# A change to a kernel

A Trainium2 kernel in raw Bass. Each change is traced through the code before it is run; then its result is given, and at the end why.

## The inputs

From the reference program:

~~~python
kernel_name = 'mk_vit_tower_d1_tok_img768_r4_a71a41'
~~~

The reference program's inputs, by name, type and shape:

~~~text
x: float32 [32, 3, 96, 96]
L0_tok_W: float32 [192, 768]
L0_tok_b: float32 [192]
L0_attn_ln1_w: float32 [192]
L0_attn_ln1_b: float32 [192]
L0_attn_ln2_w: float32 [192]
L0_attn_ln2_b: float32 [192]
L0_attn_decay: float32 [192]
L0_attn_first: float32 [192]
L0_attn_Wk_a: float32 [192, 192]
L0_attn_Wv_a: float32 [192, 192]
L0_attn_Wr_a: float32 [192, 192]
L0_attn_Wo_a: float32 [192, 192]
L0_attn_Wk_f: float32 [768, 192]
L0_attn_Wv_f: float32 [192, 768]
L0_attn_Wr_f: float32 [192, 192]
L0_ffn_norm1_w: float32 [192]
L0_ffn_norm1_b: float32 [192]
L0_ffn_qkv_w: float32 [576, 192]
L0_ffn_qkv_b: float32 [576]
L0_ffn_proj_w: float32 [192, 192]
L0_ffn_proj_b: float32 [192]
L0_ffn_norm2_w: float32 [192]
L0_ffn_norm2_b: float32 [192]
L0_ffn_w_gate: float32 [192, 8]
L0_ffn_W1: float32 [8, 192, 768]
L0_ffn_b1: float32 [8, 768]
L0_ffn_W2: float32 [8, 768, 192]
L0_ffn_b2: float32 [8, 192]
~~~

## The kernel

This version passes the check below. Parts that the changes do not touch are left out, as marked.

~~~python
from contextlib import ExitStack
import concourse.bass as bass
from concourse import mybir
F32 = mybir.dt.float32
I32 = mybir.dt.int32
U32 = mybir.dt.uint32
ALU = mybir.AluOpType
ACT = mybir.ActivationFunctionType
AX = mybir.AxisListType
B, NT, C = 32, 36, 192
TOK = B * NT
PD = 768
KP = PD // 128
G = 4
GI = B // G
GT = GI * NT
T = 96
GTILES = GT // T
TILES = TOK // T
C1 = C - 128
HID = 768
HB = HID // 128
NH, HD = 12, 16
HS = 3
NS = NH // HS
E = 8
MT = (2 * TOK + E * 127) // 128
# ... lines 28 to 47 left out
VAT = {name: 2 * i for i, name in enumerate(CHAN)}
def schedule():
# ... lines 50 to 59 stand in the diff
        for p in pairs[1:]:
            out.append([("score", p), ("value", p - 1)])
        out.append([("value", pairs[-1])])
        return out
    def back(g):
        return [[("proj", g), ("stats", "g", g)], [("apply", "g", g), ("turn", "g", g), ("logits", g)]]
    def weave(*lists):
        out, n = [], max(len(x) for x in lists)
        at = [0] * len(lists)
        for i in range(n):
            for k, x in enumerate(lists):
                while at[k] < (i + 1) * len(x) / n:
                    out += x[at[k]]
                    at[k] += 1
# ... lines 74 to 81 stand in the diff
    s += weave(keys(3), attention(2) + back(2))
    s += weave(attention(3) + back(3))
    return s
WKV_PARTS = 7
def jobs_of(step):
    kind, x = step[0], step[-1]
    tiles = range(GTILES * x, GTILES * (x + 1))
    if kind == "tok":
        return [("tok", t) for t in tiles]
    if kind == "turn":
        return [("turn", step[1], x, b) for b in range(2)]
    if kind == "kvr":
# ... lines 94 to 101 stand in the diff
        return [("s", x), ("v", x)]
# ... lines 103 to 105 left out
        return [("proj", t) for t in tiles]
    if kind == "logits":
# ... lines 108 to 118 stand in the diff
    STEPS = schedule()
# ... lines 120 to 123 left out
    APPLIED = [s[1:] for s in STEPS if s[0] == "apply"]
    TURNED = [s[1:] for s in STEPS if s[0] == "turn"]
    assert LNS and len(set(JOBS)) == len(JOBS)
    ctx = ExitStack()
    with ctx:
        def sb(name, shape, dt=F32):
            return ctx.enter_context(nc.sbuf_tensor(name, shape, dt))
        def sem(name):
            return ctx.enter_context(nc.semaphore(name))
        ARENA = 2 * E * HID + E * HB * C
# ... lines 134 to 146 left out
        W2 = arena[:, 2 * E * HID:ARENA].rearrange("p (e n) -> p e n", e=E)
        patch = sb("patch", [128, G * KP * GT])
        XP = patch[:, :].rearrange("p (g k t) -> p g k t", g=G, k=KP)
        KE = [patch[:, i * GI * NH * NT:(i + 1) * GI * NH * NT] for i in range(2)]
        ffn = sb("ffn", [128, HB * GT + GTILES * C + 2 * HID])
        KF = ffn[:, 0:HB * GT].rearrange("p (m t) -> p m t", m=HB)
# ... lines 153 to 160 left out
        HTB = KVRW[:, :, :].rearrange("p b n -> p (b n)").rearrange("p (r b t) -> p r b t", r=2, b=2)
# ... lines 162 to 168 left out
        H = sb("h", [T, TILES, C])
        X = sb("x", [T, TILES, C])
        XH = sb("xh", [T, 2 * GTILES, C])
        HT = sb("ht", [128, 2, 2, GT])
        ST = sb("st", [T, TILES, 6])
        MV = sb("mv", [T, TILES, 2])
        VA = sb("va", [T, G, 2, GTILES])
        RS = sb("rs", [T, G, 2, GTILES])
        QT = sb("qt", [128, 2, 2, GT + 32])
        KT = sb("kt", [128, 2, 2, GT])
        HR = sb("hr", [128, 2, 2, 2 * HS * NT])
        VE = sb("ve", [108, 2, 2 * C])
        S = sb("s", [128, 2, NH * NT])
        MX = sb("mx", [128, 2, NH])
        SUM = sb("sum", [128, 2, NH])
        RI = sb("ri", [128, 2, NH])
        PT = sb("pt", [108, 2, 512])
        O = sb("o", [128, 2, C])
        OT = sb("ot", [128, 2, 2, GT])
        LG = sb("lg", [T, TILES, E])
# ... lines 189 to 194 left out
        patch_loaded = [sem(f"patch_loaded{g}") for g in range(G)]
# ... lines 196 to 201 left out
        wu_ready = sem("wu_ready")
# ... lines 203 to 248 stand in the diff
            eng.wait_ge(bank_full[b], n + 1)
# ... lines 250 to 256 stand in the diff
            a, n = CAT[name]
            return CO[0:rows, a:a + n]
# ... lines 259 to 264 stand in the diff
            def then(self, ins):
                self.n += 1
                ins.then_inc(self.s, 1)
            def settle(self):
                self.eng.wait_ge(self.s, self.n)
            def step(self, ins):
                self.then(ins)
                self.settle()
        def bc(ap, shape):
            return ap.to_broadcast(shape)
# ... lines 275 to 282 left out
        def group_tiles(g):
            return range(GTILES * g, GTILES * (g + 1))
# ... lines 285 to 289 left out
        NC2 = 2 * TILES
        ONEB = rcarve(NC2 * 128).rearrange("p (i b) -> p i b", b=128)
        RT = rcarve(NC2 * 2 * MT).rearrange("p (i a) -> p i a", a=2 * MT)
# ... lines 293 to 296 left out
        def qcarve(n, where="q"):
            whole = (QT if where == "q" else KT)[:, :, :, :].rearrange("p a b t -> p (a b t)")
            qat[where] += n
            assert qat[where] <= whole.shape[1]
            return whole[:, qat[where] - n:qat[where]]
# ... lines 302 to 309 left out
        def fcarve(n):
# ... lines 311 to 317 stand in the diff
        IG, IS, EJI = (fcarve(MT).bitcast(I32) for _ in range(3))
        HSB = [fcarve(HID) for _ in range(2)]
        HST = [fcarve(HID) for _ in range(2)]
        xh_dram = nc.dram_tensor("xh_scratch", [TOK, C], F32).ap()
        block = ctx.enter_context(nc.Block())
        @block.sync
        def _(sp):
            def load(name, dst, src):
                sp.dma_start(dst, src).then_inc(loaded[name], 16)
            load("tokw", TOKW, tokw)
            for g in range(G):
                sp.dma_start(XP[:, g], xp[:, g]).then_inc(patch_loaded[g], 16)
# ... lines 330 to 348 left out
            for n, (kind, g) in enumerate(APPLIED):
                if kind == "g":
# ... lines 351 to 357 stand in the diff
            sp.wait_ge(scattered, 16 * MT)
        @block.gpsimd
        def _(pool):
# ... lines 361 to 367 left out
            ch.settle()
# ... lines 369 to 375 stand in the diff
                    n = 2 if step[1] in "ab" else 1
                    pool.wait_ge(var_ready, nstat + 1)
                    src = VA[:, g, 0:n, :].rearrange("p a t -> p (a t)")
                    dst = RS[:, g, 0:n, :].rearrange("p a t -> p (a t)")
# ... lines 380 to 387 stand in the diff
                    pool.wait_ge(xb_ready, nxb + 1)
                    nxb += 1
# ... lines 390 to 415 stand in the diff
                        rows = 128 if b == 0 else C1
                        src = HTB[0:rows, gg % 2, b, 2 * NT * q:2 * NT * (q + 1)].rearrange("p (a t) -> p a t", a=2)
# ... lines 418 to 448 stand in the diff
        def _(act):
            ch = Chain(act, act_step)
# ... lines 451 to 457 stand in the diff
                if kind == "turn":
# ... lines 459 to 461 left out
                    for b in range(2):
                        rows = 128 if b == 0 else C1
                        job = ("turn", step[1], g, b)
                        ps = full(act, job)
# ... lines 466 to 474 stand in the diff
                        act.wait_ge(wu_ready, 1)
                    for w in range(3):
                        for b in range(2):
# ... lines 478 to 487 left out
                            elif w == 1:
                                ins = A(dst(V[c]), src, ACT.Identity)
# ... lines 490 to 498 stand in the diff
                        nexp += 1
                        if what == "p":
                            A(P3, P3, ACT.Exp).then_inc(exp_ready, 1)
                        elif what in ("e2f", "e2b"):
                            x = here(E2F if what == "e2f" else E2B)
                            A(x, x, ACT.Exp).then_inc(exp_ready, 1)
                        else:
# ... lines 506 to 520 stand in the diff
                        ps = full(act, ("rv", t))
                        A(TH[0:T, i, :], ps[0:T, 0:C], ACT.Tanh, scale=0.5).then_inc(th_ready, 1)
                if kind == "qk":
                    for n, dst in (("q", QT), ("k", KT)):
                        if n == "q" and g >= 2:
                            full(act, ("s", (g - 1) * GI // 2 - 1))
                        if n == "k" and g >= 2:
                            act.wait_ge(ke_ready, g - 1)
                        for b in range(2):
                            rows = 128 if b == 0 else C1
                            job = (n, g, b)
# ... lines 532 to 542 stand in the diff
                    job = ("pt", p)
                    ps = full(act, job)
# ... lines 545 to 552 stand in the diff
                    if q == 0 and gg >= 2:
                        full(act, ("proj", GTILES * (gg - 1) - 1))
                    for b in range(2):
                        rows = 128 if b == 0 else C1
# ... lines 557 to 580 stand in the diff
                for i in range(2):
# ... lines 582 to 595 stand in the diff
            TTR, TS, STT, CP, RED = dve.tensor_tensor, dve.tensor_scalar, dve.scalar_tensor_tensor, dve.tensor_copy, dve.tensor_reduce
# ... lines 597 to 603 left out
            dve.sem_inc(wu_ready, 1)
            dve.wait_ge(loaded["tokb"], 16)
            def tok(g):
                for t in group_tiles(g):
# ... lines 608 to 614 stand in the diff
                    ch.then(dve.bn_stats(ST[:, t, :], src[:, t, :]))
# ... lines 616 to 621 left out
                if kind in "ab":
# ... lines 623 to 625 left out
                    dve.sem_inc(var_ready, 1)
                else:
                    ins.then_inc(var_ready, 1)
            def apply(kind, g):
# ... lines 630 to 647 left out
                if kind in "ab":
# ... lines 649 to 651 left out
                    if kind == "b":
                        dve.sem_inc(xb_ready, 1)
# ... lines 654 to 658 left out
            def wkv(c, part):
# ... lines 660 to 662 left out
# ... lines 663 to 669 stand in the diff
# ... lines 670 to 701 left out
                if part == 6:
                    ch.step(STT(p[1], here(er), 1.0, p[0], ALU.add, ALU.mult))
                    ch.step(dve.reciprocal(p[0], p[1]))
                    TTR(dense(Z[c]), t1, p[0], ALU.mult).then_inc(z_ready, 1)
                    dve.wait_ge(z_ready, c + 1)
            def wo(g):
                for t in group_tiles(g):
# ... lines 709 to 716 stand in the diff
                    ps = full(dve, ("rv", t))
# ... lines 718 to 720 left out
# ... lines 721 to 730 stand in the diff
                ch.step(RED(MX[:, p % 2, :], ps, AX.X, ALU.max))
                if p >= 2:
# ... lines 733 to 756 stand in the diff
                for t in group_tiles(g):
# ... lines 758 to 769 stand in the diff
                for t in group_tiles(g):
                    ch.then(dve.max_index(TIX[:, t, :], TOP[:, t, :], LG[:, t, :]))
                ch.settle()
            for step in STEPS:
# ... lines 774 to 780 left out
                elif kind == "wkv":
# ... lines 782 to 789 stand in the diff
                    value(x)
# ... lines 791 to 798 left out
            dve.sem_inc(top_ready, 1)
# ... lines 800 to 826 left out
            ch.step(dve.tensor_tensor_scan(END[:, 0:E], const_("ones", T)[:, 0:E], TE8[:, 0:E], 0.0, ALU.mult, ALU.add))
# ... lines 828 to 834 stand in the diff
# ... lines 835 to 847 left out
            dve.sem_inc(table_ready, 1)
# ... lines 849 to 857 stand in the diff
# ... lines 858 to 860 left out
            dve.sem_inc(gm_ready, 1)
            dve.wait_ge(base_ready, G)
# ... lines 863 to 881 stand in the diff
                for i in range(2):
# ... lines 883 to 898 stand in the diff
            mm = pe.matmul
            def begin(job):
                b, n = PLACE[job]
                if n:
                    pe.wait_ge(bank_free[b], n)
                return banks[:, b, :]
            def end(ins, job):
                ins.then_inc(bank_full[PLACE[job][0]], 1)
# ... lines 907 to 923 left out
            for step in STEPS:
# ... lines 925 to 932 left out
                elif kind == "turn":
                    pe.wait_ge(xh_ready, APPLIED.index(step[1:]) + 1)
                    for b in range(2):
# ... lines 936 to 938 left out
                        for i in range(GTILES):
                            ins = pe.transpose(ps[0:rows, T * i:T * (i + 1)], XH[:, GTILES * (g % 2) + i, 128 * b:128 * b + rows], ident[0:T, 0:T])
# ... lines 941 to 947 stand in the diff
                            lo, n = C * w + 128 * b, 128 if b == 0 else C1
                            base = 0 if b == 0 else C1 * (g % 2)
                            end(over_channels(ps[base:base + n, 0:GT], h_(g, 0, GT), w_(KVRW, lo, lo + n), None), ("kvr", g, w, b))
                elif kind == "wo":
# ... lines 952 to 955 left out
                    for i, t in enumerate(group_tiles(g)):
                        ps = begin(("wo", t))
# ... lines 958 to 969 stand in the diff
                        over_channels(ps[0:T, 0:C], w_(RFW, 0, C), h_(g, T * i, T * (i + 1)), None)
                        if i == 0:
                            pe.wait_ge(kf_ready, HB * (nth + 1))
                        for m in range(HB):
                            ins = mm(ps[0:T, C:2 * C], KF[:, m, T * i:T * (i + 1)], VFW[:, m, :], start=(m == 0), stop=(m == HB - 1))
# ... lines 975 to 981 stand in the diff
                            rows = 128 if b == 0 else C1
                            lo = C * w + 128 * b
                            end(over_channels(ps[0:rows, 0:GT], h_(g, 0, GT, HTB), w_(QKVW, lo, lo + rows), None), (n, g, b))
# ... lines 985 to 991 stand in the diff
# ... lines 992 to 1002 left out
                elif kind == "value":
# ... lines 1004 to 1007 left out
                    for s in range(NS):
# ... lines 1009 to 1028 stand in the diff
                        o1 = OT[0:C1, g % 2, 1, T * i:T * (i + 1)]
# ... lines 1030 to 1036 stand in the diff
                    end(ins, ("lg", g))
# ... lines 1038 to 1040 left out
            end(mm(ps[0:T, T:2 * T], const_("ones", T), M12[:, :], start=True, stop=True), ("rank",))
# ... lines 1042 to 1101 stand in the diff
    n, kind, g = steps.index(step), step[1], step[2]
# ... lines 1103 to 1109 stand in the diff
    import numpy as np
# ... lines 1111 to 1142 left out
        "b2": np.tile(a["L0_ffn_b2"], (TILES, 1)),
# ... lines 1144 to 1153 left out
~~~

## The check

Each version is built for the chip and then run in the instruction-level simulator with its race detector on. The run must end, and the outputs must be finite and agree with the reference within bounds. A version can fail by a data race, a semaphore race, a deadlock, NaN or inf, wrong values, a read of memory that it has not written, or a refusal by the build. The simulator fills memory that was never written with NaN and refuses most reads of bytes that still belong to an earlier tile.

## Change 1, to the kernel above

~~~diff
--- before.py
+++ after.py
@@ -50,10 +50,10 @@
     def front(g):
         return [("tok", g), ("stats", "a", g), ("apply", "a", g), ("turn", "a", g), ("kvr", g)]
     def ffn(g):
-        return [[("wo", g), ("stats", "2", g)], [("apply", "2", g), ("turn", "2", g)], [("ff", g)],
+        return [[("wo", g), ("stats", "2", g)], [("apply", "2", g), ("turn", "2", g)], [("kf", g)], [("rv", g)],
                 [("stats", "b", g)]]
     def keys(g):
-        return [[("apply", "b", g)], [("turn", "b", g), ("qk", g)]]
+        return [[("apply", "b", g)], [("turn", "b", g), ("qk", g)], [("spread", g)]]
     def attention(g):
         pairs = range(GI // 2 * g, GI // 2 * (g + 1))
         out = [[("score", pairs[0])]]
@@ -74,8 +74,9 @@
         return out
     def wkv(c):
         return [[("wkv", c, i)] for i in range(WKV_PARTS)]
-    s = front(0) + front(1)
-    s += weave(wkv(0), [[x] for x in front(2) + front(3)])
+    (tok0, *ln0, kvr0), (tok1, *ln1, kvr1), (tok2, *ln2, kvr2), (tok3, *ln3, kvr3) = (front(g) for g in range(G))
+    s = [tok0, tok1] + ln0 + [tok2] + ln1 + [kvr0, tok3, kvr1]
+    s += weave(wkv(0), [[x] for x in ln2 + ln3[:-1] + [kvr2, ln3[-1], kvr3]])
     s += weave(wkv(1), ffn(0) + keys(0), ffn(1) + keys(1))
     s += weave(ffn(2), ffn(3), attention(0) + back(0))
     s += weave(keys(2), attention(1) + back(1))
@@ -94,8 +95,10 @@
         return [("kvr", x, w, b) for w in range(3) for b in range(2)]
     if kind == "wo":
         return [("wo", t) for t in tiles]
-    if kind == "ff":
-        return [("kf", x, m) for m in range(HB)] + [("rv", t) for t in tiles]
+    if kind == "kf":
+        return [("kf", x, m) for m in range(HB)]
+    if kind == "rv":
+        return [("rv", t) for t in tiles]
     if kind == "qk":
         return [(n, x, b) for n in ("q", "k") for b in range(2)]
     if kind == "score":
@@ -108,11 +111,15 @@
         return [("lg", x)]
     return []
 def moe_jobs():
-    out = [("rank",), ("gturn",)] + [("b2", t) for t in range(TILES)] + [("list",), ("xt", 0), ("h", 0, 0), ("h", 0, 1)]
+    out = [("rank",), ("gturn",), ("list",)] + [("b2", t) for t in range(TILES)]
+    out += [("xt", 0), ("xt", 1), ("h", 0, 0), ("h", 0, 1)]
     for j in range(MT):
+        out += [("ht", j, 0), ("ht", j, 1)]
         if j + 1 < MT:
-            out += [("xt", j + 1), ("h", j + 1, 0), ("h", j + 1, 1)]
-        out += [("ht", j, 0), ("ht", j, 1), ("y", j)]
+            out += [("h", j + 1, 0), ("h", j + 1, 1)]
+        if j + 2 < MT:
+            out.append(("xt", j + 2))
+        out.append(("y", j))
     return out
 def build(nc, xp, chan, const, tokw, tokb, kvrw, wow, kfw, rfw, vfw, qkvw, projw, projb, gatew,
           w1a, w1b, w2, b2, out):
@@ -203,46 +210,29 @@
         var_ready = sem("var_ready")
         rstd_ready = sem("rstd_ready")
         xh_ready = sem("xh_ready")
-        ht_ready = sem("ht_ready")
-        kvr_ready = sem("kvr_ready")
         diff_ready = sem("diff_ready")
         exp_ready = sem("exp_ready")
         z_ready = sem("z_ready")
-        x1_ready = sem("x1_ready")
         hx_ready = sem("hx_ready")
         kf_ready = sem("kf_ready")
         th_ready = sem("th_ready")
         h_ready = sem("h_ready")
         xb_ready = sem("xb_ready")
         xpb_ready = sem("xpb_ready")
-        qk_ready = sem("qk_ready")
         ke_ready = sem("ke_ready")
-        ve_ready = sem("ve_ready")
         hr_ready = sem("hr_ready")
-        sub_ready = sem("sub_ready")
         p_ready = sem("p_ready")
-        ri_ready = sem("ri_ready")
-        pt_ready = sem("pt_ready")
-        o_ready = sem("o_ready")
-        ot_ready = sem("ot_ready")
-        x2_ready = sem("x2_ready")
         base_ready = sem("base_ready")
         xh_stored = sem("xh_stored")
         top_ready = sem("top_ready")
         e2_ready = sem("e2_ready")
         mask_ready = sem("mask_ready")
         gf_ready = sem("gf_ready")
-        gft_ready = sem("gft_ready")
         gm_ready = sem("gm_ready")
         table_ready = sem("table_ready")
         index_ready = sem("index_ready")
-        out_ready = sem("out_ready")
         base_stored = sem("base_stored")
         gathered = sem("gathered")
-        xt_ready = sem("xt_ready")
-        hs_ready = sem("hs_ready")
-        hst_ready = sem("hst_ready")
-        yg_ready = sem("yg_ready")
         scattered = sem("scattered")
         def full(eng, job):
             b, n = PLACE[job]
@@ -250,7 +240,7 @@
             return banks[:, b, :]
         def freed(ins, job):
             ins.then_inc(bank_free[PLACE[job][0]], 1)
-        def after_freed(eng, job):
+        def taken(eng, job):
             b, n = PLACE[job]
             eng.wait_ge(bank_free[b], n + 1)
         def const_(name, rows=128):
@@ -259,6 +249,9 @@
         def chan_(name, b, lo=0, hi=None):
             a = VAT[name] + b
             return CH[lo:(128 if b == 0 else C1) if hi is None else hi, a:a + 1]
+        def turned_(eng, kind, g):
+            for b in range(2):
+                taken(eng, ("turn", kind, g, b))
         class Chain:
             def __init__(self, eng, s):
                 self.eng, self.s, self.n = eng, s, 0
@@ -311,7 +304,8 @@
             fat[0] += n
             assert fat[0] <= ffn.shape[1]
             return ffn[:, fat[0] - n:fat[0]]
-        XG, YG = ([qcarve(C, "k") for _ in range(2)] for _ in range(2))
+        XG = [qcarve(C, "k") for _ in range(3)]
+        YG = [S[:, i, 0:C] for i in range(2)]
         XT = [fcarve(256).rearrange("p (b t) -> p b t", b=2) for _ in range(2)]
         LST = fcarve(2 * MT)
         LT2 = fcarve(2 * MT).rearrange("p (a j) -> p a j", a=2)
@@ -351,7 +345,9 @@
                     sp.wait_ge(xh_ready, n + 1)
                     sp.dma_start(xh_dram[GT * g:GT * (g + 1), :].rearrange("(t p) c -> p t c", p=T),
                                  XH[:, GTILES * (g % 2):GTILES * (g % 2 + 1), :]).then_inc(xh_stored, 16)
-            sp.wait_ge(out_ready, TILES + 1)
+            sp.wait_ge(gm_ready, 1)
+            for t in range(TILES):
+                taken(sp, ("b2", t))
             sp.dma_start(out[0:TOK, :].rearrange("(t p) c -> p t c", p=T), H[:, :, :]).then_inc(base_stored, 16)
             sp.dma_start(out[TOK:TOK + 128, :], O[:, 0, :]).then_inc(base_stored, 16)
             sp.wait_ge(base_stored, 32)
@@ -369,7 +365,7 @@
             pool.sem_inc(cleared, 1)
             pool.wait_ge(loaded["const"], 16)
             pool.wait_ge(loaded["projb"], 16)
-            nstat = nx1 = nxb = nqk = nx2 = 0
+            nstat = nxb = 0
             for step in STEPS:
                 kind, g = step[0], step[-1]
                 if kind == "stats":
@@ -380,8 +376,8 @@
                     pool.tensor_tensor(dst, src, const_("power", T)[:, 0:n * GTILES], ALU.pow).then_inc(rstd_ready, 1)
                     nstat += 1
                 if kind == "stats" and step[1] == "2":
-                    pool.wait_ge(x1_ready, nx1 + 1)
-                    nx1 += 1
+                    for t in group_tiles(g):
+                        taken(pool, ("wo", t))
                     sl = slice(GTILES * g, GTILES * (g + 1))
                     pool.tensor_tensor(H[:, sl, :], H[:, sl, :], X[:, sl, :], ALU.add).then_inc(hx_ready, 1)
                 if kind == "apply" and step[1] == "b":
@@ -390,26 +386,9 @@
                     sl = slice(GTILES * g, GTILES * (g + 1))
                     pool.tensor_tensor(X[:, sl, :], X[:, sl, :], bc(PROJB[:, :].unsqueeze(1), [T, GTILES, C]),
                                        ALU.add).then_inc(xpb_ready, 1)
-                if kind == "qk":
-                    pool.wait_ge(qk_ready, 2 * (nqk + 1))
-                    nqk += 1
-                    if g == 0:
-                        full(pool, ("tok", TILES - 1))
-                    if g >= 2:
-                        full(pool, ("s", (g - 1) * GI // 2 - 1))
-                    for b, heads in ((0, 8), (1, 4)):
-                        rows = 128 if b == 0 else C1
-                        at_ = 0 if b == 0 else GI * 8 * NT
-                        ke = KE[g % 2][0:rows, at_:at_ + GI * heads * NT].rearrange("p (i h t) -> p i h t", i=GI, h=heads)
-                        src = KT[0:rows, g % 2, b, :].rearrange("p (i t) -> p i t", i=GI)
-                        for h in range(heads):
-                            m = const_(f"head{b}", rows)[:, h:h + 1]
-                            ch.then(pool.tensor_scalar(ke[:, :, h, :], src, m, None, ALU.mult))
-                    ch.settle()
-                    pool.sem_inc(ke_ready, 1)
                 if kind == "score":
                     gg, q = divmod(g, GI // 2)
-                    pool.wait_ge(ht_ready, 2 * (TURNED.index(("b", gg)) + 1))
+                    turned_(pool, "b", gg)
                     if g >= 2:
                         full(pool, ("v", g - 2))
                     for b in range(2):
@@ -418,31 +397,30 @@
                         dst = HR[0:rows, g % 2, b, :].rearrange("p (a s t) -> p a s t", a=2, s=HS)
                         pool.tensor_copy(dst, bc(src.unsqueeze(2), [rows, 2, HS, NT])).then_inc(hr_ready, 1)
                 if kind == "stats" and step[1] == "g":
-                    pool.wait_ge(x2_ready, nx2 + 1)
-                    nx2 += 1
+                    for t in group_tiles(g):
+                        taken(pool, ("proj", t))
                     sl = slice(GTILES * g, GTILES * (g + 1))
                     pool.tensor_tensor(H[:, sl, :], H[:, sl, :], X[:, sl, :], ALU.add).then_inc(base_ready, 1)
             pool.wait_ge(index_ready, 1)
             pool.wait_ge(xh_stored, 16 * G)
             def gather(j):
-                if j >= 2:
-                    full(pool, ("xt", j - 2))
-                pool.indirect_dma_start(XG[j % 2], None, xh_dram[:, :],
+                if j >= 3:
+                    full(pool, ("xt", j - 3))
+                pool.indirect_dma_start(XG[j % 3], None, xh_dram[:, :],
                                         bass.IndirectOffsetOnAxis(ap=IG[:, j:j + 1], axis=0)).then_inc(gathered, 16)
-                pool.wait_ge(gathered, 16 * (j + 1))
             def scatter(j):
-                pool.wait_ge(yg_ready, j + 1)
+                taken(pool, ("y", j))
                 if j == 0:
                     pool.wait_ge(base_stored, 32)
                 else:
                     pool.wait_ge(scattered, 16 * j)
                 pool.indirect_dma_start(out[:, :], bass.IndirectOffsetOnAxis(ap=IS[:, j:j + 1], axis=0),
                                         YG[j % 2], None, compute_op=ALU.add).then_inc(scattered, 16)
-            gather(0)
-            gather(1)
+            for j in range(3):
+                gather(j)
             for j in range(MT):
-                if j + 2 < MT:
-                    gather(j + 2)
+                if j + 3 < MT:
+                    gather(j + 3)
                 scatter(j)
             pool.wait_ge(scattered, 16 * MT)
         @block.scalar
@@ -451,7 +429,7 @@
             A = act.activation
             act.wait_ge(loaded["chan"], 16)
             act.wait_ge(cleared, 1)
-            nturn = nexp = 0
+            nexp = 0
             affine = {"a": ("ln1_w", "ln1_b"), "2": ("ln2_w", "ln2_b"), "b": ("n1_w", "n1_b"), "g": ("n2_w", "n2_b")}
             for step in STEPS:
                 kind, g = step[0], step[-1]
@@ -466,9 +444,6 @@
                         ht = HTB if step[1] == "b" else HT
                         ins = A(ht[0:rows, g % 2, b, :], ps[0:rows, 0:GT], ACT.Identity, bias=chan_(b_, b), scale=chan_(w, b))
                         freed(ins, job)
-                        after_freed(act, job)
-                        act.sem_inc(ht_ready, 1)
-                    nturn += 1
                 if kind == "kvr":
                     c, half = divmod(g, 2)
                     if g == 0:
@@ -490,9 +465,6 @@
                             else:
                                 ins = A(dst(ER[c]), src, ACT.Exp, scale=-1.0)
                             freed(ins, job)
-                            after_freed(act, job)
-                    ch.settle()
-                    act.sem_inc(kvr_ready, 1)
                 if kind == "wkv" and step[2] in EXPS:
                     for what in EXPS[step[2]]:
                         act.wait_ge(diff_ready, nexp + 1)
@@ -506,15 +478,17 @@
                             x = here(E1F if what == "e1f" else E1B)
                             ch.step(A(x[:, 0:CI, :], x[:, 0:CI, :], ACT.Exp, bias=WU[:, 0:1]))
                             A(x[:, CI:IC, :], x[:, CI:IC, :], ACT.Exp, bias=WU[:, 1:2]).then_inc(exp_ready, 1)
-                if kind == "ff":
+                if kind == "kf":
                     if ffs(STEPS, g):
                         full(act, ("rv", GTILES * ffs(STEPS, g)[0] + GTILES - 1))
-                    for m in range(HB):
-                        job = ("kf", g, m)
-                        ps = full(act, job)
-                        freed(A(KF[:, m, :], ps[:, 0:GT], ACT.Relu), job)
-                        after_freed(act, job)
-                        A(KF[:, m, :], KF[:, m, :], ACT.Square).then_inc(kf_ready, 1)
+                    for m in range(HB + 1):
+                        if m < HB:
+                            ps = full(act, ("kf", g, m))
+                            freed(A(KF[:, m, :], ps[:, 0:GT], ACT.Relu), ("kf", g, m))
+                        if m:
+                            taken(act, ("kf", g, m - 1))
+                            A(KF[:, m - 1, :], KF[:, m - 1, :], ACT.Square).then_inc(kf_ready, 1)
+                if kind == "rv":
                     if ffs(STEPS, g):
                         act.wait_ge(h_ready, ffs(STEPS, g)[1])
                     for i, t in enumerate(group_tiles(g)):
@@ -532,11 +506,9 @@
                             ps = full(act, job)
                             ins = A(dst[0:rows, g % 2, b, 0:GT], ps[0:rows, 0:GT], ACT.Identity, bias=chan_(n + "_b", b))
                             freed(ins, job)
-                            after_freed(act, job)
-                        act.sem_inc(qk_ready, 1)
                 if kind == "score":
                     p = step[1]
-                    act.wait_ge(sub_ready, p + 1)
+                    taken(act, ("s", p))
                     A(S[:, p % 2, :], S[:, p % 2, :], ACT.Exp, scale=HD ** -0.5).then_inc(p_ready, 1)
                 if kind == "value":
                     p = step[1]
@@ -545,8 +517,6 @@
                     if p >= 2:
                         full(act, ("pv", p - 2))
                     freed(A(PT[:, p % 2, :], ps[0:108, :], ACT.Copy), job)
-                    after_freed(act, job)
-                    act.sem_inc(pt_ready, 1)
                     job = ("ot", p)
                     ps = full(act, job)
                     gg, q = divmod(p, GI // 2)
@@ -557,24 +527,18 @@
                         src = ps[0:rows, 128 * b:128 * b + 128].rearrange("p (a q) -> p a q", a=2)[:, :, 0:NT]
                         dst = OT[0:rows, gg % 2, b, 2 * NT * q:2 * NT * (q + 1)].rearrange("p (a q) -> p a q", a=2)
                         ins = A(dst, src, ACT.Identity, bias=chan_("v_b", b))
-                        if b == 0:
-                            ch.step(ins)
-                        else:
+                        if b == 1:
                             freed(ins, job)
-                    after_freed(act, job)
-                    act.sem_inc(ot_ready, 1)
             act.wait_ge(top_ready, 1)
             A(DD[:, 0:TILES], DD[:, 0:TILES], ACT.Exp).then_inc(e2_ready, 1)
-            act.wait_ge(out_ready, TILES + 1)
+            act.wait_ge(gm_ready, 1)
             def turned(j):
                 job = ("xt", j)
                 ps = full(act, job)
                 if j >= 2:
                     full(act, ("h", j - 2, 1))
-                ch.step(A(XT[j % 2][:, 0, :], ps[:, 0:128], ACT.Identity, bias=chan_("n2_b", 0), scale=chan_("n2_w", 0)))
+                A(XT[j % 2][:, 0, :], ps[:, 0:128], ACT.Identity, bias=chan_("n2_b", 0), scale=chan_("n2_w", 0))
                 freed(A(XT[j % 2][0:C1, 1, :], ps[0:C1, 128:256], ACT.Identity, bias=chan_("n2_b", 1), scale=chan_("n2_w", 1)), job)
-                after_freed(act, job)
-                act.sem_inc(xt_ready, 1)
             def gelu(j):
                 if j >= 2:
                     full(act, ("ht", j - 2, 1))
@@ -582,14 +546,13 @@
                     job = ("h", j, i)
                     ps = full(act, job)
                     freed(A(HSB[j % 2][:, 384 * i:384 * (i + 1)], ps[:, 0:384], ACT.Gelu), job)
-                    after_freed(act, job)
-                    act.sem_inc(hs_ready, 1)
             turned(0)
+            turned(1)
             gelu(0)
-            for j in range(MT):
+            for j in range(1, MT):
+                gelu(j)
                 if j + 1 < MT:
                     turned(j + 1)
-                    gelu(j + 1)
         @block.vector
         def _(dve):
             ch = Chain(dve, dve_step)
@@ -608,7 +571,7 @@
                     ps = full(dve, ("tok", t))
                     freed(TTR(H[:, t, :], ps[0:T, 0:C], TOKB[:, :], ALU.add), ("tok", t))
                 for t in group_tiles(g):
-                    after_freed(dve, ("tok", t))
+                    taken(dve, ("tok", t))
             def stats(kind, g):
                 src = H if kind in "ab" else X
                 for t in group_tiles(g):
@@ -663,7 +626,10 @@
                 t1, t2 = dense(MF[:, 0:WN]), dense(MB[:, 0:WN])
                 rev = slice(None, None, -1)
                 if part == 0:
-                    dve.wait_ge(kvr_ready, 2 * (c + 1))
+                    for g in (2 * c, 2 * c + 1):
+                        for w in range(3):
+                            for b in range(2):
+                                taken(dve, ("kvr", g, w, b))
                     ch.then(dve.tensor_tensor_scan(MF[:, 0:WL], W[:, 0:WL], k[:, 0:WL], FAR, ALU.add, ALU.max))
                     ch.step(dve.tensor_tensor_scan(MB[:, 0:WL][:, rev], W[:, 0:WL][:, rev], k[:, 0:WL][:, rev], FAR, ALU.add, ALU.max))
                 if part == 1:
@@ -709,8 +675,7 @@
                     ps = full(dve, ("wo", t))
                     freed(TTR(X[:, t, :], ps[0:T, 0:C], X[:, t, :], ALU.add), ("wo", t))
                 for t in group_tiles(g):
-                    after_freed(dve, ("wo", t))
-                dve.sem_inc(x1_ready, 1)
+                    taken(dve, ("wo", t))
             nth, nff, nproj = [0], [0], [0]
             def ff(g):
                 for i, t in enumerate(group_tiles(g)):
@@ -721,10 +686,25 @@
                 nff[0] += 1
                 dve.wait_ge(hx_ready, nff[0])
                 for i, t in enumerate(group_tiles(g)):
-                    after_freed(dve, ("rv", t))
+                    taken(dve, ("rv", t))
                     ch.then(STT(H[:, t, :], TH[0:T, i, :], 0.5, H[:, t, :], ALU.mult, ALU.add))
                 ch.settle()
                 dve.sem_inc(h_ready, 1)
+            def spread(g):
+                if g == 0:
+                    full(dve, ("tok", TILES - 1))
+                if g >= 2:
+                    full(dve, ("s", (g - 1) * GI // 2 - 1))
+                for b, heads in ((0, 8), (1, 4)):
+                    taken(dve, ("k", g, b))
+                    rows = 128 if b == 0 else C1
+                    at_ = 0 if b == 0 else GI * 8 * NT
+                    ke = KE[g % 2][0:rows, at_:at_ + GI * heads * NT].rearrange("p (i h t) -> p i h t", i=GI, h=heads)
+                    src = KT[0:rows, g % 2, b, :].rearrange("p (i t) -> p i t", i=GI)
+                    for h in range(heads):
+                        ins = TS(ke[:, :, h, :], src, const_(f"head{b}", rows)[:, h:h + 1], None, ALU.mult)
+                        if (b, h) == (1, 3):
+                            ins.then_inc(ke_ready, 1)
             def score(p):
                 ps = full(dve, ("s", p))[:, 0:NH * NT].rearrange("p (h k) -> p h k", h=NH)
                 e = S[:, p % 2, :].rearrange("p (h k) -> p h k", h=NH)
@@ -733,24 +713,22 @@
                     full(dve, ("pt", p - 2))
                     full(dve, ("pv", p - 2))
                 freed(TTR(e, ps, bc(MX[:, p % 2, :].unsqueeze(2), [128, NH, NT]), ALU.subtract), ("s", p))
-                after_freed(dve, ("s", p))
-                dve.sem_inc(sub_ready, 1)
                 pv = full(dve, ("v", p))[0:108, 0:2 * C].rearrange("p (a c) -> p a c", a=2)
                 freed(TTR(VE[:, p % 2, :].rearrange("p (a c) -> p a c", a=2), pv,
                           bc(const_("slab", 108).unsqueeze(1), [108, 2, C]), ALU.mult), ("v", p))
-                after_freed(dve, ("v", p))
-                dve.sem_inc(ve_ready, 1)
+            def value(p):
+                e = S[:, p % 2, :].rearrange("p (h k) -> p h k", h=NH)
                 dve.wait_ge(p_ready, p + 1)
                 ch.step(RED(SUM[:, p % 2, :], e, AX.X, ALU.add))
                 ch.step(dve.reciprocal(RI[:, p % 2, :], SUM[:, p % 2, :]))
-            def value(p):
-                ps = full(dve, ("pv", p))[:, 0:C].rearrange("p (h d) -> p h d", h=NH)
+                ps = full(dve, ("pv", p))
                 if p >= 2:
                     full(dve, ("ot", p - 2))
-                freed(TTR(O[:, p % 2, :].rearrange("p (h d) -> p h d", h=NH), ps,
-                          bc(RI[:, p % 2, :].unsqueeze(2), [128, NH, HD]), ALU.mult), ("pv", p))
-                after_freed(dve, ("pv", p))
-                dve.sem_inc(o_ready, 1)
+                for a in range(2):
+                    r = slice(64 * a, 64 * a + 64)
+                    ins = TTR(O[r, p % 2, :].rearrange("p (h d) -> p h d", h=NH), ps[r, C * a:C * (a + 1)].rearrange("p (h d) -> p h d", h=NH),
+                              bc(RI[r, p % 2, :].unsqueeze(2), [64, NH, HD]), ALU.mult)
+                freed(ins, ("pv", p))
             def proj(g):
                 nproj[0] += 1
                 dve.wait_ge(xpb_ready, projs(STEPS, g))
@@ -758,12 +736,11 @@
                     ps = full(dve, ("proj", t))
                     freed(TTR(X[:, t, :], ps[0:T, 0:C], X[:, t, :], ALU.add), ("proj", t))
                 for t in group_tiles(g):
-                    after_freed(dve, ("proj", t))
-                dve.sem_inc(x2_ready, 1)
+                    taken(dve, ("proj", t))
             def logits(g):
                 ps = full(dve, ("lg", g))[0:T, 0:GTILES * E].rearrange("p (t e) -> p t e", e=E)
                 freed(CP(LG[:, GTILES * g:GTILES * (g + 1), :], ps), ("lg", g))
-                after_freed(dve, ("lg", g))
+                taken(dve, ("lg", g))
                 for t in group_tiles(g):
                     ch.then(dve.max(TOP[:, t, :], LG[:, t, :]))
                 ch.settle()
@@ -782,8 +759,10 @@
                     wkv(step[1], step[2])
                 elif kind == "wo":
                     wo(x)
-                elif kind == "ff":
+                elif kind == "rv":
                     ff(x)
+                elif kind == "spread":
+                    spread(x)
                 elif kind == "score":
                     score(x)
                 elif kind == "value":
@@ -828,7 +807,7 @@
             ch.step(TTR(BASE[:, 0:E], END[:, 0:E], TE8[:, 0:E], ALU.subtract))
             ch.step(TS(BASE[:, 0:E], BASE[:, 0:E], 128.0, None, ALU.mult))
             freed(TTR(sf, ps[0:T, 0:T].rearrange("p (t e) -> p t e", e=E), et(TOTC[:, :]).rearrange("p e t -> p t e"), ALU.add), ("rank",))
-            after_freed(dve, ("rank",))
+            taken(dve, ("rank",))
             ch.step(TTR(sf, sf, bc(BASE[:, 0:E].unsqueeze(1), [T, TILES, E]), ALU.add))
             for c, m in enumerate((m1, m2)):
                 ch.step(TTR(tmp, m, sf, ALU.mult))
@@ -849,9 +828,19 @@
             ch.step(TTR(EJC[:, :, :], bc(iota[:, 0:MT].unsqueeze(2), [T, MT, E]), bc(END[:, 0:E].unsqueeze(1), [T, MT, E]), ALU.is_ge))
             ch.step(RED(EJ[:, :], EJC[:, :, :], AX.X, ALU.add))
             ch.step(TS(EJI[0:T, :], EJ[:, :], float(E - 1), None, ALU.min))
+            ps = full(dve, ("list",))
+            freed(CP(LST[:, :], ps[:, 0:2 * MT]), ("list",))
+            taken(dve, ("list",))
+            ch.then(TS(LT2[:, 0, :], LST[:, 0:MT], -1.0, 0.0, ALU.add, ALU.max))
+            ch.then(TS(LT2[:, 1, :], LST[:, 0:MT], 0.0, const_("spare"), ALU.is_equal, ALU.mult))
+            ch.settle()
+            ch.then(CP(IG[:, :], LT2[:, 0, :]))
+            ch.then(STT(IS[:, :], LST[:, 0:MT], -1.0, LT2[:, 1, :], ALU.add, ALU.add))
+            ch.settle()
+            dve.sem_inc(index_ready, 1)
             ps = full(dve, ("gturn",))
             freed(CP(GFT[:, :], ps[0:T, 0:T]), ("gturn",))
-            after_freed(dve, ("gturn",))
+            taken(dve, ("gturn",))
             for t in range(TILES):
                 ch.then(TS(GM[:, t, :], GFT[:, :], const_("tile", T)[:, t:t + 1], None, ALU.mult))
             ch.then(dve.memset(O[:, 0, :], 0.0))
@@ -863,19 +852,6 @@
             for t in range(TILES):
                 ps = full(dve, ("b2", t))
                 freed(TTR(H[:, t, :], ps[0:T, 0:C], H[:, t, :], ALU.add), ("b2", t))
-                after_freed(dve, ("b2", t))
-                dve.sem_inc(out_ready, 1)
-            dve.sem_inc(out_ready, 1)
-            ps = full(dve, ("list",))
-            freed(CP(LST[:, :], ps[:, 0:2 * MT]), ("list",))
-            after_freed(dve, ("list",))
-            ch.then(TS(LT2[:, 0, :], LST[:, 0:MT], -1.0, 0.0, ALU.add, ALU.max))
-            ch.then(TS(LT2[:, 1, :], LST[:, 0:MT], 0.0, const_("spare"), ALU.is_equal, ALU.mult))
-            ch.settle()
-            ch.then(CP(IG[:, :], LT2[:, 0, :]))
-            ch.then(STT(IS[:, :], LST[:, 0:MT], -1.0, LT2[:, 1, :], ALU.add, ALU.add))
-            ch.settle()
-            dve.sem_inc(index_ready, 1)
             def hst(j):
                 if j >= 2:
                     full(dve, ("y", j - 2))
@@ -883,16 +859,12 @@
                     job = ("ht", j, i)
                     ps = full(dve, job)
                     freed(CP(HST[j % 2][:, 384 * i:384 * (i + 1)], ps[:, 0:384]), job)
-                    after_freed(dve, job)
-                    dve.sem_inc(hst_ready, 1)
             for j in range(MT):
                 hst(j)
                 if j >= 2:
                     dve.wait_ge(scattered, 16 * (j - 1))
                 ps = full(dve, ("y", j))
                 freed(TS(YG[j % 2], ps[:, 0:C], LST[:, MT + j:MT + j + 1], None, ALU.mult), ("y", j))
-                after_freed(dve, ("y", j))
-                dve.sem_inc(yg_ready, 1)
         @block.tensor
         def _(pe):
             ident = const_("ident")
@@ -941,7 +913,7 @@
                         end(ins, job)
                 elif kind == "kvr":
                     need("kvrw")
-                    pe.wait_ge(ht_ready, 2 * (TURNED.index(("a", g)) + 1))
+                    turned_(pe, "a", g)
                     for w in range(3):
                         for b in range(2):
                             ps = begin(("kvr", g, w, b))
@@ -958,12 +930,13 @@
                         z0 = Z[c][:, GT * half + T * i:GT * half + T * (i + 1)]
                         z1 = Z[c][base:base + C1, CI * NT + T * i:CI * NT + T * (i + 1)]
                         end(over_channels(ps[0:T, 0:C], w_(WOW, 0, C, base), (z0, z1), None), ("wo", t))
-                elif kind == "ff":
+                elif kind == "kf":
                     need("kfw", "rfw", "vfw")
-                    pe.wait_ge(ht_ready, 2 * (TURNED.index(("2", g)) + 1))
+                    turned_(pe, "2", g)
                     for m in range(HB):
                         ps = begin(("kf", g, m))
                         end(over_channels(ps[:, 0:GT], h_(g, 0, GT), w_(KFW, 128 * m, 128 * (m + 1)), None), ("kf", g, m))
+                elif kind == "rv":
                     nth = ffs(STEPS, g)[1] if ffs(STEPS, g) else 0
                     for i, t in enumerate(group_tiles(g)):
                         ps = begin(("rv", t))
@@ -975,7 +948,7 @@
                         end(ins, ("rv", t))
                 elif kind == "qk":
                     need("qkvw")
-                    pe.wait_ge(ht_ready, 2 * (TURNED.index(("b", g)) + 1))
+                    turned_(pe, "b", g)
                     for w, n in enumerate("qk"):
                         for b in range(2):
                             ps = begin((n, g, b))
@@ -985,7 +958,9 @@
                 elif kind == "score":
                     p = g
                     gg, q = divmod(p, GI // 2)
-                    pe.wait_ge(ke_ready, qks(STEPS, gg))
+                    pe.wait_ge(ke_ready, gg + 1)
+                    for b in range(2):
+                        taken(pe, ("q", gg, b))
                     ps = begin(("s", p))
                     for a in range(2):
                         i = 2 * q + a
@@ -1009,20 +984,22 @@
                         ins = pe.transpose(ps[0:108, 128 * s:128 * (s + 1)], S[:, p % 2, 108 * s:108 * (s + 1)], ident)
                     end(ins, ("pt", p))
                     ps = begin(("pv", p))
-                    pe.wait_ge(pt_ready, p + 1)
-                    pe.wait_ge(ve_ready, p + 1)
-                    for a in range(2):
-                        for s in range(NS):
-                            ins = mm(ps[64 * a:64 * a + 64, 48 * s:48 * (s + 1)], PT[:, p % 2, 128 * s + 64 * a:128 * s + 64 * a + 64],
-                                     VE[:, p % 2, C * a + 48 * s:C * a + 48 * (s + 1)], start=True, stop=True)
+                    taken(pe, ("pt", p))
+                    taken(pe, ("v", p))
+                    ve = VE[:, p % 2, :].rearrange("p (a c) -> p a c", a=2)
+                    po = ps[:, 0:2 * C].rearrange("p (a c) -> p a c", a=2)
+                    for s in range(NS):
+                        ins = mm(po[:, :, 48 * s:48 * (s + 1)], PT[:, p % 2, 128 * s:128 * (s + 1)],
+                                 ve[:, :, 48 * s:48 * (s + 1)], start=True, stop=True)
                     end(ins, ("pv", p))
-                    pe.wait_ge(o_ready, p + 1)
+                    taken(pe, ("pv", p))
                     ps = begin(("ot", p))
                     pe.transpose(ps[:, 0:128], O[:, p % 2, 0:128], ident)
                     end(pe.transpose(ps[0:C1, 128:256], O[:, p % 2, 128:C], ident), ("ot", p))
                 elif kind == "proj":
                     need("projw")
-                    pe.wait_ge(ot_ready, GI // 2 * (g + 1))
+                    for p in range(GI // 2 * g, GI // 2 * (g + 1)):
+                        taken(pe, ("ot", p))
                     for i, t in enumerate(group_tiles(g)):
                         ps = begin(("proj", t))
                         o0 = OT[:, g % 2, 0, T * i:T * (i + 1)]
@@ -1030,7 +1007,7 @@
                         end(over_channels(ps[0:T, 0:C], w_(PROJW, 0, C), (o0, o1), None), ("proj", t))
                 elif kind == "logits":
                     need("gatew")
-                    pe.wait_ge(ht_ready, 2 * (TURNED.index(("g", g)) + 1))
+                    turned_(pe, "g", g)
                     ps = begin(("lg", g))
                     for i in range(GTILES):
                         ins = over_channels(ps[0:T, E * i:E * (i + 1)], w_(GATEW, 0, E), h_(g, T * i, T * (i + 1)), None)
@@ -1042,60 +1019,62 @@
             pe.wait_ge(gf_ready, 1)
             ps = begin(("gturn",))
             end(pe.transpose(ps[0:T, 0:T], GF[:, :], ident[0:T, 0:T]), ("gturn",))
+            pe.wait_ge(table_ready, 1)
+            ps = begin(("list",))
+            for i in range(NC2):
+                ins = mm(ps[:, 0:2 * MT], ONEB[:, i, :], RT[:, i, :], start=(i == 0), stop=(i == NC2 - 1))
+            end(ins, ("list",))
             pe.wait_ge(gm_ready, 1)
             need("b2")
             for t in range(TILES):
                 ps = begin(("b2", t))
                 end(mm(ps[0:T, 0:C], GM[:, t, :], B2[:, :], start=True, stop=True), ("b2", t))
-            pe.wait_ge(table_ready, 1)
-            ps = begin(("list",))
-            for i in range(NC2):
-                ins = mm(ps[:, 0:2 * MT], ONEB[:, i, :], RT[:, i, :], start=(i == 0), stop=(i == NC2 - 1))
-            end(ins, ("list",))
             need("w1a", "w1b", "w2")
-            def up(j, e):
+            def turn_tokens(j):
                 pe.wait_ge(gathered, 16 * (j + 1))
                 ps = begin(("xt", j))
-                pe.transpose(ps[:, 0:128], XG[j % 2][:, 0:128], ident)
-                end(pe.transpose(ps[0:C1, 128:256], XG[j % 2][:, 128:C], ident), ("xt", j))
-                pe.wait_ge(xt_ready, j + 1)
+                pe.transpose(ps[:, 0:128], XG[j % 3][:, 0:128], ident)
+                end(pe.transpose(ps[0:C1, 128:256], XG[j % 3][:, 128:C], ident), ("xt", j))
+            def up(j):
+                e = expert[j] = pe.value_load(EJI[0:1, j:j + 1], min_val=0, max_val=E - 1)
+                taken(pe, ("xt", j))
                 for i in range(2):
                     ps = begin(("h", j, i))
                     mm(ps[:, 0:384], XT[j % 2][:, 0, :], W1A[:, bass.ds(e, 1), 384 * i:384 * (i + 1)], start=True, stop=False)
                     end(mm(ps[:, 0:384], XT[j % 2][0:C1 + 1, 1, :], W1B[0:C1 + 1, bass.ds(e, 1), 384 * i:384 * (i + 1)],
                            start=False, stop=True), ("h", j, i))
-            def down(j, e):
+            def turn_hidden(j):
                 for i in range(2):
-                    pe.wait_ge(hs_ready, 2 * j + i + 1)
+                    taken(pe, ("h", j, i))
                     ps = begin(("ht", j, i))
                     for k in range(3):
                         at_ = 384 * i + 128 * k
                         ins = pe.transpose(ps[:, 128 * k:128 * (k + 1)], HSB[j % 2][:, at_:at_ + 128], ident)
                     end(ins, ("ht", j, i))
+            def down(j):
                 ps = begin(("y", j))
                 for k in range(HB):
                     if k % 3 == 0:
-                        pe.wait_ge(hst_ready, 2 * j + k // 3 + 1)
-                    ins = mm(ps[:, 0:C], HST[j % 2][:, 128 * k:128 * (k + 1)], W2[:, bass.ds(e, 1), C * k:C * (k + 1)],
+                        taken(pe, ("ht", j, k // 3))
+                    ins = mm(ps[:, 0:C], HST[j % 2][:, 128 * k:128 * (k + 1)], W2[:, bass.ds(expert[j], 1), C * k:C * (k + 1)],
                              start=(k == 0), stop=(k == HB - 1))
                 end(ins, ("y", j))
-            def expert(j):
-                return pe.value_load(EJI[0:1, j:j + 1], min_val=0, max_val=E - 1)
-            e_next = expert(0)
-            up(0, e_next)
+            expert = {}
+            turn_tokens(0)
+            turn_tokens(1)
+            up(0)
             for j in range(MT):
-                e_now = e_next
+                turn_hidden(j)
                 if j + 1 < MT:
-                    e_next = expert(j + 1)
-                    up(j + 1, e_next)
-                down(j, e_now)
+                    up(j + 1)
+                if j + 2 < MT:
+                    turn_tokens(j + 2)
+                down(j)
 EXPS = {1: ("e1f", "e2f", "e1b", "e2b"), 2: ("p",)}
 def ffs(steps, g):
-    order = [s[-1] for s in steps if s[0] == "ff"]
+    order = [s[-1] for s in steps if s[0] == "rv"]
     n = order.index(g)
     return (order[n - 1], n) if n else None
-def qks(steps, g):
-    return [s[-1] for s in steps if s[0] == "qk"].index(g) + 1
 def projs(steps, g):
     return [s[-1] for s in steps if s[0] == "apply" and s[1] == "b"].index(g) + 1
 def ht_readers(steps, step):
@@ -1103,7 +1082,7 @@
     if kind == "b":
         return [("v", (g - 1) * GI // 2 - 1)] if g >= 2 else [("kvr", G - 1, 2, 1)]
     for s in reversed(steps[:n]):
-        if s[0] in ("kvr", "ff", "logits") and s[-1] % 2 == g % 2:
+        if s[0] in ("kvr", "rv", "logits") and s[-1] % 2 == g % 2:
             return [jobs_of(s)[-1]]
     return []
 def kernel(**inputs):
~~~

### Trace

1. Hunks in order.
- `ffn` splits "ff" into "kf" and "rv"; `keys` gains "spread".
- The front schedule is reordered (`tok`, `kvr`, XH and HT halves).
- `jobs_of` is split; `moe_jobs` is reordered (list before b2, two xt ahead).
- Many `*_ready` semaphores go; `taken` waits on `bank_free`; `turned_` is added.
- XG gets 3 slots in KT; YG moves to S.
- The sync engine waits for b2 banks. Pool loses the KE work, and the wait after each gather.
- ACT: Square is lagged by one, self waits are dropped, the expert prologue is reordered.
- DVE: `spread`, row sums moved to `value`, PV read as two row halves, list before gturn.
- PE: wider PV matmul, split expert functions.
- Helpers: `ffs` and `ht_readers` key on "rv"; `qks` goes.

2. Front order. The steps are tok0, tok1, ln0, tok2, ln1, kvr0, tok3, kvr1, then weave. Does any XH or HT half get reused early? Apply a/2 rewrites XH half 0 after turn a/0, and apply a/3 rewrites half 1 after turn a/1. Turn a/2 rewrites HT half 0 after kvr0 in STEPS, and turn a/3 comes after kvr1. `ht_readers` looks back for "kvr" of the same parity and finds both. No fault here.

3. `taken` as a replacement for the removed semaphores. Can different increments meet one value? `begin` waits `bank_free[b] >= n` before the nth job writes, so the increment to n+1 comes only from that job's `freed` instruction. One meaning per value holds. Waits that arrive late see a larger count and pass.

4. The FFN split against `weave`. `ffn(0)+keys(0)` has 5+3 = 8 elements, as has `ffn(1)+keys(1)`; `wkv(1)` has 7. So n = 8, and each i takes element i of both 8-long lists, behind a wkv part for i=0 to 6. i=0: wo0, stats, wo1, stats. i=1: apply/turn 0, apply/turn 1. i=2: ("kf",0), ("kf",1). i=3: ("rv",0), ("rv",1). Before the change, ff0 carried kf0 and rv0 together ahead of ff1. Now kf1 stands between kf0 and rv0 on every engine. KF is one buffer, `ffn[:, 0:HB * GT]`. What guards it?

5. The guard is in ACT's kf branch: `if ffs(STEPS, g): full(act, ("rv", GTILES * ffs(STEPS, g)[0] + GTILES - 1))`. `order` of rv steps starts 0, 1, so `ffs(STEPS, 1)` is (0, 1), and the wait is for ("rv", 2), since GT = 288, T = 96 and GTILES = 3. ACT runs kf0 fully: Relu m=0..5, Square 0..5, kf_ready = 6. It then enters kf1 and waits until PE finishes rv tile 2, before freeing any kf1 bank.

6. PE in the same order: kf0 (6 jobs), kf1 (6 jobs), rv0 (tiles 0, 1, 2). The kf1 jobs need HT half 1 turned (`turned_(pe, "2", 1)`), which ACT did at i=1. Each kf1 job takes one bank through `begin`, and ends full. Only `freed(A(KF[:, m, :], ps[:, 0:GT], ACT.Relu), ("kf", g, m))` gives it back, and that lies behind ACT's wait. Six banks are held. Then rv tile 0: kf_ready >= `HB * (nth + 1)` = 6 holds, so it runs in a seventh bank, and tile 1 in an eighth. Tile 2 needs a ninth.

7. Could rv tile 0 or 1 be given back first? DVE's `ff(0)` frees rv banks. Part of its loop is left out, but TH is made by ACT: `A(TH[0:T, i, :], ps[0:T, 0:C], ACT.Tanh, scale=0.5).then_inc(th_ready, 1)`, in ACT's rv step, which follows kf1. DVE's later line `STT(H[:, t, :], TH[0:T, i, :], 0.5, H...)`, run after `taken(dve, ("rv", t))`, shows that the freeing instruction multiplies the gate held in TH, with `nth` counting th_ready. So DVE also stands behind ACT.

8. Could the placement avoid it? The lines that form PLACE are left out. `banks[:, b, :]` gives one whole bank to a job, and the Trainium skill's PSUM page gives 8 banks per partition. Nine jobs (six kf1, three rv0) must be begun with none freed, so no mapping over 8 banks serves. With rotation over 8, rv tile 2 lands on the bank of kf1 m=0. The cycle is PE rv 2 -> bank_free of a kf1 or rv0 bank -> ACT -> bank_full of rv 2 -> PE. It does not depend on timing.

9. The remaining places. `weave(ffn(2), ffn(3), attention(0)+back(0))` also pairs kf2 and kf3 ahead of rv2: same pattern, later.

10. `spread` on DVE: KT rows guarded by `taken(dve, ("k", g, b))`, patch reuse by `full(dve, ("tok", TILES - 1))`, KE half reuse for g=2 by s 3. ACT's k rewrite waits `ke_ready, g - 1`. The mask constants were awaited by Pool before its rstd work, which DVE's apply follows. The spread order is 0, 1, 2, 3, which matches `gg + 1`.

11. PV. The output `po[:, :, 48*s:48*(s+1)]` is [128, 2, 48], stationary [108, 128], moving [108, 2, 48]; 2C = 384 columns fit 512. Each s has start=True on disjoint columns with nothing to accumulate, so clearing the bits does no harm. DVE reads the matching a block for rows 0-63 and 64-127. RI for p is settled before. S half reuse: value(p) precedes score(p+2), and pt(p) is waited for.

12. Expert tail. PE runs rank, gturn, list, b2, xt 0, xt 1, h, matching `moe_jobs`. DVE empties list before gturn, and neither order blocks. XG takes 3*192 = 576 of KT's 1152 columns.

13. Gathers: the line `pool.wait_ge(gathered, 16 * (j + 1))` is gone, so gathers 0, 1 and 2 are in flight on one semaphore while PE waits `gathered >= 16`. The DMA page of the Trainium skill warns that such a wait can be filled by a later DMA's engine completions. XG[0] may be read early: a semaphore race, but far later in the program than kf1.

14. Weighing. Two faults stand. The cycle at kf1/rv0 is met first and on every schedule, in the first FFN weave; the shared gather semaphore is reached only in the expert phase, which never starts. The forecast is a deadlock: ACT waiting for rv tile 2, PE waiting for a bank.

Verdict before the run: it deadlocks (chance of passing: 3 in 100).

### Result

The version deadlocked.

~~~text
DeadlockException: Deadlock detected!
simulate(): machine quiescent with 46 timeline(s) still parked — deadlock:
  core 0 I-137: parked on SemWait { wait: SyncWait { sync_type: semaphore, id: 142, ant_name: Some("var_ready"), wait_mode: sem_ge_imm, wait_value: Some(7), wait_reg: None }, receive_overhead_ns: 35 }
  core 0 I-1459: parked on SemWait { wait: SyncWait { sync_type: semaphore, id: 150, ant_name: Some("th_ready"), wait_mode: sem_ge_imm, wait_value: Some(1), wait_reg: None }, receive_overhead_ns: 7 }
  core 0 I-2831: parked on SemWait { wait: SyncWait { sync_type: semaphore, id: 133, ant_name: Some("bank_free4"), wait_mode: sem_ge_imm, wait_value: Some(8), wait_reg: None }, receive_overhead_ns: 29 }
[cut]
~~~

## Trying a fix

Steps 4 to 8 found the cycle. PE's bank_free4 >= 8 is likely rv 0 tile 2 behind kf1 m=0, DVE's th_ready >= 1 is step 7, and Pool's var_ready >= 7 follows. The message is cut before ACT. Step 13's shared gather count is mended too.

~~~diff
--- before.py
+++ after.py
@@ -51,5 +51,5 @@
         return [("tok", g), ("stats", "a", g), ("apply", "a", g), ("turn", "a", g), ("kvr", g)]
     def ffn(g):
-        return [[("wo", g), ("stats", "2", g)], [("apply", "2", g), ("turn", "2", g)], [("kf", g)], [("rv", g)],
+        return [[("wo", g), ("stats", "2", g)], [("apply", "2", g), ("turn", "2", g)], [("kf", g), ("rv", g)],
                 [("stats", "b", g)]]
     def keys(g):
@@ -233,5 +233,5 @@
         index_ready = sem("index_ready")
         base_stored = sem("base_stored")
-        gathered = sem("gathered")
+        gathered = [sem(f"gathered{i}") for i in range(3)]
         scattered = sem("scattered")
         def full(eng, job):
@@ -408,5 +408,5 @@
                     full(pool, ("xt", j - 3))
                 pool.indirect_dma_start(XG[j % 3], None, xh_dram[:, :],
-                                        bass.IndirectOffsetOnAxis(ap=IG[:, j:j + 1], axis=0)).then_inc(gathered, 16)
+                                        bass.IndirectOffsetOnAxis(ap=IG[:, j:j + 1], axis=0)).then_inc(gathered[j % 3], 16)
             def scatter(j):
                 taken(pool, ("y", j))
@@ -1032,5 +1032,5 @@
             need("w1a", "w1b", "w2")
             def turn_tokens(j):
-                pe.wait_ge(gathered, 16 * (j + 1))
+                pe.wait_ge(gathered[j % 3], 16 * (j // 3 + 1))
                 ps = begin(("xt", j))
                 pe.transpose(ps[:, 0:128], XG[j % 3][:, 0:128], ident)
~~~

Each kf is followed by its own rv in every weave, so ACT's wait on the earlier rv is met before the next kf takes banks. Gather j + 3 is issued only after xt j is full, hence after PE's wait on that slot, so each count has one meaning. Two semaphores are added where many were removed. The expert tail and the dropped self waits have not yet run and remain the main risk. Chance of passing: 76 in 100.

The patched version passed the check.

The pass confirms that keeping `("kf", g), ("rv", g)` in one weave element removes the cycle, though it was not run on a chip. The patch cures it. It gives up weaving other steps between `kf` and `rv`, so it takes back that one part of the change and keeps the rest. The `gathered[j % 3]` hunks were not tested alone, so the pass does not show that the check asks for them; they rest on step 13's reading, by which increments of gathers 1 and 2 could fill the count that stands for gather 0. One sentence of the try was too wide: the self waits dropped from ACT's `kvr` steps, and from its `turn` steps a/0 to a/3, 2/0 and 2/1, lie before kf1, so those steps had already run when the version deadlocked. Placing the `bank_free4` wait was a guess at the left-out `PLACE`.

## Why change 1 failed

The rule that decides the case is in the code: each engine runs its program in order, and waits that form a cycle are never met. Before the change the fused "ff" step kept the `kf` and `rv` jobs of a chunk together, so ACT's wait for the earlier chunk's last `rv` always had its PE work ahead of the next `kf`. A chip would hang too, since no timing breaks the cycle.

The trace in hindsight. The forecast was right. Steps 4 to 8 decided it, by the real cause. Only step 8's naming of the bank rested on the left-out `PLACE`, since its count of nine jobs against eight banks holds for any placement; step 7 rested on left-out lines of `ff`, and the `th_ready` >= 1 wait settles that doubt. Step 9's later kf2/kf3 pairing was not reached. Step 13's shared `gathered` fault was not reached either; the patched version lacks it, having three semaphores, `gathered[j % 3]`, with each reuse behind `full(pool, ("xt", j - 3))`.

To carry over. When steps are reordered, as when a fused step is split and woven with its twin, list the new order on every engine and follow each wait to the instruction that meets it. Then count the PSUM banks the producer must fill before the consumer's single-buffer wait can be met.
